# A change to a kernel

A Trainium2 kernel in raw Bass. Each change is traced through the code before it is run; then its result is given, and at the end why.

## The inputs

From the reference program:

~~~python
kernel_name = 'mk_xattn_seq_d2_seqx_r8_6b010e'
~~~

The reference program's inputs, by name, type and shape:

~~~text
x: float32 [64, 128, 160]
ctx_768: float32 [64, 77, 96]
L0_xattn_n1_g: float32 [160]
L0_xattn_n1_b: float32 [160]
L0_xattn_q1: float32 [160, 160]
L0_xattn_k1: float32 [160, 160]
L0_xattn_v1: float32 [160, 160]
L0_xattn_o1_w: float32 [160, 160]
L0_xattn_o1_b: float32 [160]
L0_xattn_n2_g: float32 [160]
L0_xattn_n2_b: float32 [160]
L0_xattn_q2: float32 [160, 160]
L0_xattn_k2: float32 [96, 160]
L0_xattn_v2: float32 [96, 160]
L0_xattn_o2_w: float32 [160, 160]
L0_xattn_o2_b: float32 [160]
L0_xattn_n3_g: float32 [160]
L0_xattn_n3_b: float32 [160]
L0_xattn_ff_w1: float32 [160, 1280]
L0_xattn_ff_b1: float32 [1280]
L0_xattn_ff_w2: float32 [640, 160]
L0_xattn_ff_b2: float32 [160]
L1_xattn_g1: float32 [160]
L1_xattn_be1: float32 [160]
L1_xattn_wq1: float32 [160, 1280]
L1_xattn_wk1: float32 [160, 1280]
L1_xattn_wv1: float32 [160, 1280]
L1_xattn_wo1: float32 [1280, 160]
L1_xattn_bo1: float32 [160]
L1_xattn_g2: float32 [160]
L1_xattn_be2: float32 [160]
L1_xattn_wq2: float32 [160, 1280]
L1_xattn_wk2: float32 [96, 1280]
L1_xattn_wv2: float32 [96, 1280]
L1_xattn_wo2: float32 [1280, 160]
L1_xattn_bo2: float32 [160]
L1_xattn_g3: float32 [160]
L1_xattn_be3: float32 [160]
L1_xattn_w_ff1: float32 [160, 1280]
L1_xattn_b_ff1: float32 [1280]
L1_xattn_w_ff2: float32 [640, 160]
L1_xattn_b_ff2: float32 [160]
~~~

## The kernel

This version passes the check below. Parts that the changes do not touch are left out, as marked.

~~~python
import numpy as np
import concourse.bass as bass
from concourse import mybir
from contextlib import ExitStack
F32 = mybir.dt.float32
F32R = mybir.dt.float32r
ALU = mybir.AluOpType
ACT = mybir.ActivationFunctionType
AX = mybir.AxisListType
P = 128
SEQS, TOK, D = 64, 128, 160
CTX_TOK, CTX_D = 77, 96
HEADS = 20
FF = 640
MAIN = 128
REM = D - MAIN
STACK = 3 * REM
GROUP = 4
GROUPS = HEADS // GROUP
PAIR = 2
PSTEPS = PAIR * GROUPS
QSTEPS = 2 * PSTEPS
PAIRS = SEQS // PAIR
# ... lines 24 to 29 stand in the diff
    return not isinstance(count, int) or count > 0
def address(engine, value):
    return value if isinstance(value, int) else engine.snap(value)
def clear(nc, semaphores):
    with nc.Block() as block:
        @block.sync
        def _(sp):
            for semaphore in semaphores:
                sp.sem_clear(semaphore)
class Machine:
    def __init__(self, nc):
        self.nc, self.stage_semaphores = nc, []
    def semaphore(self, ctx, name):
        self.stage_semaphores.append(ctx.enter_context(self.nc.semaphore(name)))
# ... lines 44 to 47 left out
class Norm:
    def __init__(self, m, ctx, tag, bank, done_reading):
        nc = m.nc
        sb = lambda name, shape, dt=F32: ctx.enter_context(nc.sbuf_tensor(f"{tag}_{name}", shape, dt))
        sem = lambda name: m.semaphore(ctx, f"{tag}_{name}")
        self.m, self.bank, self.done_reading = m, bank, done_reading
# ... lines 54 to 68 left out
        self.s_biased = sem("x_biased")
# ... lines 70 to 106 left out
    def gpsimd_bias(self, e, n, seq):
        nc, m = self.m.nc, self.m
        if due(n + 1):
            e.wait_ge(self.s_h, n + 1)
        nc.gpsimd.tensor_tensor(m.xpair(seq), m.xpair(seq), m.out_bias[:].unsqueeze(1).broadcast_to([P, PAIR, D]),
                                ALU.add).then_inc(self.s_biased, 1)
    def tensor_transpose(self, e, n):
# ... lines 114 to 121 left out
        for part in range(2):
            for a in range(PAIR):
                last = nc.tensor.transpose(self.bank[:, part * PAIR * P + a * P: part * PAIR * P + (a + 1) * P],
                                           self.h[:, a, part * P:(part + 1) * P], self.m.ident[:])
        last.then_inc(self.s_hT, 1)
    def scalar_affine(self, e, n, par, parts_used):
# ... lines 128 to 132 left out
        for part in range(2):
            nc.scalar.activation(self.y[:, part, :], self.bank[:, part * PAIR * P:(part + 1) * PAIR * P], ACT.Identity,
                                 bias=m.norm_cols[:, 2 * part + 1:2 * part + 2],
                                 scale=m.norm_cols[:, 2 * part:2 * part + 1]).then_inc(self.s_y, 1)
# ... lines 137 to 141 left out
        nc.scalar.copy(self.high[par][:], self.y[:, 0, :]).then_inc(self.s_high, 1)
        nc.scalar.copy(self.yhigh[:], self.y[:, 1, :]).then_inc(self.s_high, 1)
    def vector_split(self, e, n, par):
        nc, m = self.m.nc, self.m
        if due(n * 2 + 2):
            e.wait_ge(self.s_high, n * 2 + 2)
# ... lines 148 to 154 stand in the diff
        sem = lambda name: m.semaphore(ctx, f"{tag}_{name}")
        WIDE = 1280
        plain = [[sb(f"plain{i}{part}", [P, WIDE]) for part in range(2)] for i in range(len(jobs))]
        scaled = [sb(f"scaled{part}", [P, WIDE]) for part in range(2)]
        rem_high = sb("rem_high", [P, WIDE], F32R)
        s_load = [sem(f"load{i}") for i in range(len(jobs))]
        s_extra = sem("extra")
        s_x = sem("x_in")
        s_scaled = sem("scaled")
# ... lines 164 to 170 stand in the diff
        for i, (src, parts, cols, scale, thrice) in enumerate(jobs):
            for part in range(2 if src.shape[0] == D else 1):
                units.append((i, part, STACK if part else min(MAIN, src.shape[0]), thrice or scale != 1.0))
        @block.sync
        def _(sp):
            for i, (src, parts, cols, scale, thrice) in enumerate(jobs):
                rows = min(MAIN, src.shape[0])
                sp.dma_start(plain[i][0][0:rows, 0:cols], src[0:rows, :]).then_inc(s_load[i], 16)
                if src.shape[0] == D:
                    for c in range(3):
                        sp.dma_start(plain[i][1][c * REM:(c + 1) * REM, 0:cols], src[MAIN:D, :]).then_inc(s_load[i], 16)
            for dst, src in x_loads:
# ... lines 183 to 196 stand in the diff
            laid = rems = 0
            for u, (i, part, rows, first) in enumerate(units):
                src, (high, low, stack), cols, scale, thrice = jobs[i]
                wide = GROUPS * P if thrice else cols
                w = (scaled[part] if first else plain[i][part])[0:rows, 0:wide]
                laid += first
                if first:
                    act.wait_ge(s_scaled, laid)
                else:
                    act.wait_ge(s_load[i], 16 * (4 if src.shape[0] == D else 1))
                if part and rems:
                    act.wait_ge(s_rest, u - 1)
                rems += part
                nc.scalar.copy((rem_high if part else high)[0:rows, 0:wide], w).then_inc(s_high, 1)
            act.wait_ge(s_extra, 16 * len(extra_loads))
        @block.vector
        def _(dve):
            zeros = 0
            for u, (i, part, rows, first) in enumerate(units):
                src, (high, low, stack), cols, scale, thrice = jobs[i]
                wide = GROUPS * P if thrice else cols
                w = plain[i][part][0:rows, 0:cols]
                dve.wait_ge(s_load[i], 16 * (4 if src.shape[0] == D else 1))
                if first and u >= 2:
                    dve.wait_ge(s_rest, u - 1)
                if thrice:
                    t, dh = scaled[part][0:rows, 0:wide], cols // HEADS
                    nc.vector.memset(t, 0.0).then_inc(s_zero, 1)
                    zeros += 1
                    dve.wait_ge(s_zero, zeros)
                    nc.vector.tensor_scalar(
                        t.rearrange("p (h c) -> p h c", h=HEADS)[:, :, 0:3 * dh].rearrange("p h (c d) -> p h c d", c=3),
                        w.rearrange("p (h d) -> p h d", h=HEADS).unsqueeze(2).broadcast_to([rows, HEADS, 3, dh]),
                        scale, None, ALU.mult).then_inc(s_scaled, 1)
                    w = t
                elif first:
                    nc.vector.tensor_scalar(scaled[part][0:rows, 0:wide], w, scale, None, ALU.mult).then_inc(s_scaled, 1)
                    w = scaled[part][0:rows, 0:wide]
                dve.wait_ge(s_high, u + 1)
                if part:
                    nc.vector.scalar_tensor_tensor(
                        out=stack[0:rows, 0:wide], in0=rem_high[0:rows, 0:wide].bitcast(F32),
                        scalar=m.minus_last_row[0:rows, 0:1], in1=w, op0=ALU.mult, op1=ALU.add).then_inc(s_rest, 1)
                else:
                    nc.vector.tensor_tensor(low[0:rows, 0:wide], w, high[0:rows, 0:wide].bitcast(F32),
                                            ALU.subtract).then_inc(s_rest, 1)
def products(nc, out, pairs):
    for i, (stationary, moving) in enumerate(pairs):
        last = nc.tensor.matmul(out, stationary, moving, start=(i == 0), stop=(i == len(pairs) - 1))
    return last
def norm_loads(m, g, b, out_bias):
    loads = []
    for c, v in ((0, g), (1, b)):
        col = v.rearrange("(n a) -> n a", a=1)
# ... lines 251 to 254 left out
def attention(m, tag, dh, cross, g, b, wq, wk, wv, wo, bo, context, x_loads=()):
    nc = m.nc
    small = dh < 32
    NK = CTX_TOK if cross else TOK
    TILES = GROUPS if small else HEADS * dh // P
# ... lines 260 to 277 stand in the diff
        bank = lambda name: ctx.enter_context(nc.psum_tensor(f"{tag}_{name}_bank", [P, 512], F32))
        packed = small or cross
        scores_banks = ctx.enter_context(nc.psum_tensor(f"{tag}_scores_banks", [P, 2, 512], F32))
        SCORES_LAG = 1 if packed else 0
        def head_scores(k, j):
# ... lines 283 to 288 stand in the diff
        if small:
            qstack = [sb(f"qstack{i}", [P, TILES, PAIR * P], F32R) for i in range(2)]
            kstack = sb("kstack", [P, TILES, PAIR * NK], F32R)
            kblocks = [sb(f"kblocks{i}", [P, TILES, PAIR, GROUP * NK], F32R) for i in range(2)]
# ... lines 293 to 307 stand in the diff
            ctx_low = [sb(f"ctx_low{i}", [P, PAIR * NK], F32R) for i in range(2)]
        s_ctx = [sem(f"ctx_in{i}") for i in range(2)]
        s_ctxT = sem("ctxT")
        s_scores = sem("scores")
        s_negmax = sem("negmax_ready")
        s_exp = sem("exp")
        s_rsums = sem("rsums_ready")
        s_probs = sem("probs_ready")
# ... lines 316 to 321 stand in the diff
        s_qkproj = sem("qkproj")
        s_qkhigh = sem("qkhigh")
        s_qk = sem("qk_ready")
        s_kblocks = [sem(f"kblocks{i}_ready") for i in range(2)]
# ... lines 326 to 332 stand in the diff
        number = lambda q, k: q * QSTEPS + k
        pair_of = lambda q, k: q * 2 + k // PSTEPS
        seq_of = lambda q, k: q * 4 + k // GROUPS
        def tile_at(q, k):
            s = k % PSTEPS
            if not live(pair_of(q, k) + 1, PAIRS):
                return None
            return s, (k // PSTEPS + 1) % 2, (pair_of(q, k) + 1) * PSTEPS + s
        def chunk_at(q, k):
            s = k % PSTEPS
# ... lines 343 to 361 stand in the diff
            def step(q, k):
                n, ahead = number(q, k), pair_of(q, k) + 2
                if cross and k % PSTEPS == 0 and live(ahead, PAIRS):
                    par = (k // PSTEPS) % 2
                    source = context(address(sp, q * 4 + 2 * (k // PSTEPS) + 4))
                    if due(ahead - 1):
                        sp.wait_ge(s_ctxT, ahead - 1)
                    sp.dma_start(ctx_in[par][0:NK, :, :], source).then_inc(s_ctx[par], 16)
                if small and k % PSTEPS == GROUPS and live(ahead - 1, PAIRS):
                    par = (k // PSTEPS + 1) % 2
                    if isinstance(n, int) and n < 0:
                        sp.wait_ge(s_zero, len(zeroed))
                    if due((ahead - 1) * PSTEPS + GROUPS):
                        sp.wait_ge(s_qk, (ahead - 1) * PSTEPS + GROUPS)
                    for j in range(GROUP):
                        rows = slice(32 * j, 32 * j + 32)
                        sp.dma_start(kblocks[par][rows, :, :, j * NK:(j + 1) * NK].bitcast(F32),
                                     kstack[rows, :, :].bitcast(F32).rearrange("p t (a k) -> p t a k", a=PAIR)).then_inc(s_kblocks[par], 16)
            run(sp, step)
        @block.gpsimd
# ... lines 382 to 394 stand in the diff
                    nc.gpsimd.tensor_tensor(probs[i][:], probs[i][:], rsums[i][:].unsqueeze(2).broadcast_to([P, GROUP, NK]),
                                            ALU.mult).then_inc(s_probs, 1)
            run(pool, step)
        @block.scalar
        def _(act):
            def step(q, k):
                n, s, ahead = number(q, k), k % PSTEPS, pair_of(q, k) + 2
                tile = tile_at(q, k)
                if tile and small:
# ... lines 404 to 409 left out
                    nc.scalar.copy(qk_high[t % 2][:, 0:width], qk_bank[:, 0:width]).then_inc(s_qkhigh, 1)
                if live(n, STEPS):
                    i = k % 4
                    if due(n + 1):
                        act.wait_ge(s_negmax, n + 1)
# ... lines 415 to 422 stand in the diff
                    if due(r + 1):
                        act.wait_ge(s_qkproj, r + 1)
                    if due(n):
                        act.wait_ge(s_scores, n)
                    if cross:
                        if isinstance(n, int) and n < 0:
                            act.wait_ge(s_zero, len(zeroed))
                        nc.scalar.copy(qk[par][:, t, 0:PAIR * P], qk_bank[:, 0:PAIR * P])
                        for half in range(2):
                            rows = slice(half * dh, (half + 1) * dh)
                            last = nc.scalar.copy(
                                qk[par][rows, t, PAIR * P:].rearrange("p (a b k) -> p a b k", a=PAIR, b=2)[:, :, half, :],
                                qk_bank[rows, PAIR * P:PAIR * P + PAIR * NK].rearrange("p (a k) -> p a k", a=PAIR))
# ... lines 436 to 448 stand in the diff
                    if due(r + 1):
                        act.wait_ge(s_vproj, r + 1)
                    if due((pair_of(q, k) - 1) * PSTEPS + (a + 1) * GROUPS):
# ... lines 452 to 458 stand in the diff
                        nc.scalar.copy(v[slot][0:NK, c * GROUP:(c + 1) * GROUP, :],
                                       v_bank[0:NK, 0:VCH].rearrange("p (h d) -> p h d", h=GROUP)).then_inc(s_v, 1)
                if s == 4 and live(ahead, PAIRS):
                    norm.scalar_affine(act, ahead, (k // PSTEPS) % 2, (s_vproj, (ahead - 1) * VN))
                if cross and s == 6 and live(ahead, PAIRS):
# ... lines 464 to 466 left out
                    if due((ahead - 1) * VN):
                        act.wait_ge(s_vproj, (ahead - 1) * VN)
                    nc.scalar.copy(ctx_high[par][0:CTX_D, :], h_bank[0:CTX_D, 0:PAIR * NK]).then_inc(s_ctx_high, 1)
            run(act, step)
        @block.vector
        def _(dve):
            def step(q, k):
                n, s, ahead = number(q, k), k % PSTEPS, pair_of(q, k) + 2
                seq_ahead = q * 4 + 2 * (k // PSTEPS) + 4
                if s == 1 and live(ahead, PAIRS):
                    norm.wait_stats(dve, ahead)
                if live(n, STEPS):
                    if due(n + 1):
                        dve.wait_ge(s_scores, n + 1)
                    if due(n - 3):
                        dve.wait_ge(s_exp, n - 3)
                    if packed:
                        heads, best = scores_banks[:, k % 2, 0:GROUP * NK].rearrange("p (h k) -> p h k", h=GROUP), negmax[k % 4][:]
                    else:
                        heads = scores_banks[:, :, 0:2 * NK].rearrange("p b (c k) -> p b c k", c=2)
                        best = negmax[k % 4][:].rearrange("p (c b) -> p b c", b=2)
# ... lines 488 to 494 stand in the diff
                    if due(n - 4):
                        dve.wait_ge(s_probs, n - 4)
                    nc.vector.reciprocal(rsums[i][:], sums[i][:]).then_inc(s_rsums, 1)
                tile = tile_at(q, k)
                if tile and small:
# ... lines 500 to 502 left out
                    if s == 0:
                        if due(16 * GROUP * half(q, k)):
                            dve.wait_ge(s_kblocks[(par + 1) % 2], 16 * GROUP * half(q, k))
                    width = PAIR * NK if t < GROUPS else PAIR * P
                    stack, minus = (kstack, m.minus_last8) if t < GROUPS else (qstack[par], m.minus_low8)
# ... lines 508 to 534 stand in the diff
                    norm.vector_stats(dve, ahead, seq_ahead)
                if s == 2 and live(ahead, PAIRS):
                    norm.vector_h(dve, ahead, seq_ahead)
# ... lines 538 to 545 left out
            def half(q, k):
# ... lines 547 to 549 left out
        def _(pe):
            def step(q, k):
# ... lines 552 to 577 left out
                if tile:
# ... lines 579 to 590 left out
                    if not small or t >= GROUPS:
                        last = products(nc, qk_bank[:, 0:PAIR * P],
# ... lines 593 to 597 left out
                    elif cross:
                        ch, cl = ctx_high[tpar][0:CTX_D, :], ctx_low[tpar][0:CTX_D, :]
                        last = products(nc, kout, [(kh[0:CTX_D, cols], ch), (kh[0:CTX_D, cols], cl), (kl[0:CTX_D, cols], ch)])
# ... lines 601 to 613 stand in the diff
                    ca, c, slot, r = chunk
# ... lines 615 to 620 stand in the diff
                        tok = slice(ca * NK, (ca + 1) * NK)
                        ch, cl = ctx_high[tpar][0:CTX_D, tok], ctx_low[tpar][0:CTX_D, tok]
                        last = products(nc, v_bank[0:NK, 0:VCH],
                                        [(ch, vh[0:CTX_D, cols]), (ch, vl[0:CTX_D, cols]), (cl, vh[0:CTX_D, cols])])
                    else:
                        tok = slice(ca * P, (ca + 1) * P)
                        hh, hl, hs = norm.high[tpar][:, tok], norm.low[tpar][:, tok], norm.stack[tpar][0:STACK, tok]
# ... lines 628 to 658 stand in the diff
                    norm.tensor_transpose(pe, ahead)
                if cross and s == 6 and live(ahead, PAIRS):
                    cpar = (k // PSTEPS) % 2
                    if due(ahead * 2 + 2):
                        pe.wait_ge(norm.s_y, ahead * 2 + 2)
                    pe.wait_ge(s_ctx[cpar], (q + (k // PSTEPS + 2) // 2 + 1) * 16 if cpar == 0 else (q + (k // PSTEPS + 1) // 2 + 1) * 16)
                    for b2 in range(PAIR):
                        last = nc.tensor.transpose(h_bank[0:CTX_D, b2 * NK:(b2 + 1) * NK], ctx_in[cpar][0:NK, b2, :], m.ident[0:NK, 0:NK])
                    last.then_inc(s_ctxT, 1)
            run(pe, step)
def feed_forward(m, tag, gelu, g, b, w1, b1, w2, b2, out=None):
    nc = m.nc
    TILES = FF // P
    bias1 = m.bias1
    loads = norm_loads(m, g, b, b2)
# ... lines 674 to 676 left out
    with ExitStack() as ctx:
        sb = lambda name, shape, dt=F32: ctx.enter_context(nc.sbuf_tensor(f"{tag}_{name}", shape, dt))
        sem = lambda name: m.semaphore(ctx, f"{tag}_{name}")
        bank = lambda name: ctx.enter_context(nc.psum_tensor(f"{tag}_{name}_bank", [P, 512], F32))
        up_bank = [bank(f"up{i}") for i in range(2)]
        y_bank = [[bank(f"y{i}{a}") for a in range(PAIR)] for i in range(2)]
        h_bank = bank("h")
        s_never = sem("unused")
        norm = Norm(m, ctx, tag, h_bank, lambda n: (s_never, 0))
# ... lines 686 to 691 left out
        s_resid = sem("resid")
        s_store = sem("store")
        ctx.callback(m.end_stage)
        block = ctx.enter_context(nc.Block())
        BODY = 2 * TILES
        number = lambda q, k: q * BODY + k
# ... lines 698 to 704 stand in the diff
                    step(q, k)
            for k in range(BODY + 4):
                step(QUADS - 1, k)
        @block.sync
        def _(sp):
            if out is None:
                return
            def step(q, k):
                n = number(q, k)
                if (k - 3) % TILES == TILES - 1 and live(n - 3, TOTAL):
                    seq = address(sp, q * 4 + 2 * ((k - 3) // TILES))
                    if due(pair_of(q, k - 3) + 1):
                        sp.wait_ge(s_resid, pair_of(q, k - 3) + 1)
                    sp.dma_start(out[bass.ds(seq, PAIR), :, :].rearrange("s p d -> p s d"), m.xpair(seq)).then_inc(s_store, 16)
            run(sp, step)
            sp.wait_ge(s_store, 16 * PAIRS)
# ... lines 721 to 732 stand in the diff
            def step(q, k):
                n, s, ahead = number(q, k), k % TILES, pair_of(q, k) + 1
                if live(n, TOTAL):
                    if due(n + 1):
                        act.wait_ge(s_up, n + 1)
                    if due(n - 1):
# ... lines 739 to 752 stand in the diff
                    if due(n + 1):
                        dve.wait_ge(s_gate, n + 1)
                    if due(n - 1):
                        dve.wait_ge(s_down, n - 1)
                    nc.vector.scalar_tensor_tensor(out=act_t[k % 2][:], in0=up_bank[k % 2][:, 0:PAIR * P],
                                                   scalar=bias1[:, s:s + 1], in1=gate[k % 2][:], op0=ALU.add,
                                                   op1=ALU.mult).then_inc(s_hidden, 1)
                if (k - 3) % TILES == TILES - 1 and live(n - 3, TOTAL):
                    seq, ypar = q * 4 + 2 * ((k - 3) // TILES), ((k - 3) // TILES) % 2
                    if due(n - 2):
                        dve.wait_ge(s_down, n - 2)
                    if due(pair_of(q, k - 3) + 1):
                        dve.wait_ge(norm.s_biased, pair_of(q, k - 3) + 1)
                    for a in range(PAIR):
                        xt = m.xs(seq, a)
                        last = nc.vector.tensor_tensor(xt, y_bank[ypar][a][:, 0:D], xt, ALU.add)
                    last.then_inc(s_resid, 1)
                if live(ahead, PAIRS):
                    if s == 0:
# ... lines 772 to 780 stand in the diff
            def step(q, k):
                n, s, ahead = number(q, k), k % TILES, pair_of(q, k) + 1
                par = (k // TILES) % 2
                if live(n, TOTAL):
                    if s == 0:
                        pe.wait_ge(norm.s_split, pair_of(q, k) + 1)
# ... lines 787 to 790 left out
                    for half in range(2):
                        cols = slice(half * FF + s * P, half * FF + (s + 1) * P)
                        last = products(nc, up_bank[k % 2][:, half * PAIR * P:(half + 1) * PAIR * P],
                                        [(wh[:, cols], hh), (wh[:, cols], hl), (wl[:, cols], hh), (ws[0:STACK, cols], hs)])
                    last.then_inc(s_up, 1)
                if live(n - 2, TOTAL):
# ... lines 797 to 799 left out
                    if t == 0:
                        if due(pair_of(q, k - 2) - 1):
                            pe.wait_ge(s_resid, pair_of(q, k - 2) - 1)
                    for a in range(PAIR):
# ... lines 804 to 810 stand in the diff
    m = Machine(nc)
    with ExitStack() as ctx:
        sb = lambda name, shape, dt=F32: ctx.enter_context(nc.sbuf_tensor(name, shape, dt))
        m.x = sb("x_tokens", [P, SEQS * D])
        m.wparts = [[sb(f"w{i}_{part}", [P, 1280], F32R) for part in ("high", "low", "stack")] for i in range(3)]
        m.wo = sb("w_out", [P, 10, D])
# ... lines 817 to 819 left out
        m.ident = sb("ident", [P, P])
# ... lines 821 to 836 left out
            def _(pool):
                made = [0]
                def link(instruction):
                    made[0] += 1
                    instruction.then_inc(s_pool, 1)
                    pool.wait_ge(s_pool, made[0])
                link(nc.gpsimd.memset(m.ident[:], 0.0))
                link(nc.gpsimd.affine_select(out=m.ident[:], in_=m.ident[:], compare_op=ALU.not_equal, fill=1.0, base=0,
                                             pattern=[[-1, P]], channel_multiplier=1))
                link(nc.gpsimd.memset(m.minus_half[:], -0.5))
                link(nc.gpsimd.memset(m.eps[:], EPS))
                for tile, row in ((m.minus_low_row, 1), (m.minus_last_row, 2)):
                    link(nc.gpsimd.memset(tile[:], 0.0))
                    link(nc.gpsimd.memset(tile[row * REM:(row + 1) * REM, :], -1.0))
                link(nc.gpsimd.memset(band[:], -1.0))
                for i in range(2):
                    lo = 8 * (i + 1)
                    link(nc.gpsimd.affine_select(out=band[:, i, :], in_=band[:, i, :], compare_op=ALU.is_ge, fill=0.0, base=-lo,
                                                 pattern=[[-32, GROUP]], channel_multiplier=1))
                    link(nc.gpsimd.affine_select(out=band[:, i, :], in_=band[:, i, :], compare_op=ALU.is_ge, fill=0.0,
                                                 base=lo + 7, pattern=[[32, GROUP]], channel_multiplier=-1))
            @block.vector
            def _(dve):
                dve.wait_ge(s_pool, 13)
                for i, tile in enumerate((m.minus_low8, m.minus_last8)):
                    nc.vector.tensor_reduce(out=tile[:], in_=band[:, i, :], axis=AX.X, op=ALU.add)
        x_in, c_in = A["x"], A["ctx_768"]
        context = lambda seq: c_in[bass.ds(seq, PAIR), :, :].rearrange("s p d -> p s d")
        CH = 4
        x_loads = [(m.x[:, i * CH * D:(i + 1) * CH * D].rearrange("p (s d) -> p s d", d=D),
                    x_in[i * CH:(i + 1) * CH, :, :].rearrange("s p d -> p s d")) for i in range(SEQS // CH)]
# ... lines 868 to 888 left out
~~~

## The check

Each version is built for the chip and then run in the instruction-level simulator with its race detector on. The run must end, and the outputs must be finite and agree with the reference within bounds. A version can fail by a data race, a semaphore race, a deadlock, NaN or inf, wrong values, a read of memory that it has not written, or a refusal by the build. The simulator fills memory that was never written with NaN and refuses most reads of bytes that still belong to an earlier tile.

## Change 1, to the kernel above

~~~diff
--- before.py
+++ after.py
@@ -24,6 +24,7 @@
 QUADS = SEQS // (2 * PAIR)
 STEPS = SEQS * GROUPS
 EPS = 1e-5
+MOVES = (1, 3)
 def live(value, total):
     return not isinstance(value, int) or 0 <= value < total
 def due(count):
@@ -148,7 +149,7 @@
         nc.vector.tensor_tensor(self.low[par][:], self.y[:, 0, :], self.high[par][:].bitcast(F32), ALU.subtract)
         nc.vector.scalar_tensor_tensor(out=self.stack[par][:], in0=self.yhigh[:].bitcast(F32), scalar=m.minus_low_row[:, 0:1],
                                        in1=self.y[:, 1, :], op0=ALU.mult, op1=ALU.add).then_inc(self.s_split, 1)
-def prepare_weights(m, tag, jobs, extra_loads, fills=(), x_loads=()):
+def prepare_weights(m, tag, jobs, extra_loads, x_loads=()):
     nc = m.nc
     with ExitStack() as ctx:
         sb = lambda name, shape, dt=F32: ctx.enter_context(nc.sbuf_tensor(f"{tag}_{name}", shape, dt))
@@ -164,7 +165,6 @@
         s_high = sem("high")
         s_rest = sem("rest")
         s_zero = sem("zero")
-        s_fill = sem("fill")
         ctx.callback(m.end_stage)
         block = ctx.enter_context(nc.Block())
         units = []
@@ -183,14 +183,8 @@
                 sp.dma_start(dst, src).then_inc(s_x, 16)
             if x_loads:
                 sp.wait_ge(s_x, 16 * len(x_loads))
-        @block.gpsimd
-        def _(pool):
-            for dst in fills:
-                nc.gpsimd.memset(dst, 0.0).then_inc(s_fill, 1)
         @block.scalar
         def _(act):
-            if fills:
-                act.wait_ge(s_fill, len(fills))
             with nc.allow_non_contiguous_dma(reason="small parameters, one value per partition"):
                 for dst, src in extra_loads:
                     act.dma_start(dst, src).then_inc(s_extra, 16)
@@ -260,18 +254,14 @@
     inner = HEADS * dh
     scale = float(dh) ** -0.5
     VCH = inner if small else inner // GROUPS
-    KD = CTX_D if cross else MAIN
     wo_tiles = m.wo[:, 0:TILES, :]
     loads = norm_loads(m, g, b, bo)
-    fills = []
     if small:
-        fills.append(wo_tiles)
-        for j in range(GROUP):
-            loads.append((m.wo[32 * j:32 * j + dh, 0:TILES, :], wo.rearrange("(g j d) n -> j d g n", g=GROUPS, j=GROUP)[j]))
+        loads += [(m.wo[0:MAIN, 0, :], wo[0:MAIN, :]), (m.wo[P - REM:P, 1, :], wo[MAIN:D, :])]
     else:
         loads.append((wo_tiles, wo.rearrange("(t p) n -> p t n", p=P)))
     prepare_weights(m, tag + "w", [(wq, m.wparts[0], inner, scale, small), (wk, m.wparts[1], inner, 1.0, small),
-                                   (wv, m.wparts[2], inner, 1.0, False)], loads, fills, x_loads)
+                                   (wv, m.wparts[2], inner, 1.0, False)], loads, x_loads)
     with ExitStack() as ctx:
         sb = lambda name, shape, dt=F32: ctx.enter_context(nc.sbuf_tensor(f"{tag}_{name}", shape, dt))
         sem = lambda name: m.semaphore(ctx, f"{tag}_{name}")
@@ -283,6 +273,9 @@
             bank, col = (k % 2, j * NK) if packed else (j % 2, (j // 2) * NK)
             return scores_banks[:, bank, col:col + NK]
         pt_bank, out_bank, qk_bank, v_bank, y_bank, h_bank = (bank(x) for x in ("pt", "out", "qk", "v", "y", "h"))
+        out_banks, flips = (out_bank, v_bank), y_bank[:, 2 * P:4 * P]
+        if small:
+            v_bank = y_bank
         s_ctx_high = sem("ctx_high")
         s_ctx_split = sem("ctx_split")
         norm = Norm(m, ctx, tag, h_bank, (lambda n: (s_ctx_split, n)) if cross else (lambda n: (s_ctx_split, 0)))
@@ -293,15 +286,19 @@
             qk_high = [sb(f"qk_high{i}", [P, 512], F32R) for i in range(2)]
         else:
             qk = [sb(f"qk{i}", [P, TILES, PAIR * P + PAIR * NK * (2 if cross else 1)]) for i in range(2)]
-        VW = 32 if small else dh
+        VW = dh + 1 if small else dh
+        T_LAG, V_LAG, Y_LAG = (2, 3, 6) if small else (3, 4, 5)
         v = [sb(f"v{i}", [P, HEADS, VW]) for i in range(4)]
         probs = [sb(f"probs{i}", [P, GROUP, NK]) for i in range(4)]
         negmax = [sb(f"negmax{i}", [P, GROUP]) for i in range(4)]
         sums = [sb(f"sums{i}", [P, GROUP]) for i in range(4)]
         rsums = [sb(f"rsums{i}", [P, GROUP]) for i in range(4)]
         probsT = [sb(f"probsT{i}", [P, GROUP, P]) for i in range(2)]
-        OT = 1 if small else 2
+        OT = 2
         outT = [sb(f"outT{i}", [P, OT * P]) for i in range(2)]
+        if small:
+            heads_out = sb("heads_out", [P, HEADS, dh])
+            out_rsums = sb("out_rsums", [P, HEADS, 1])
         if cross:
             ctx_in = [sb(f"ctx_in{i}", [P, PAIR, CTX_D]) for i in range(2)]
             ctx_high = [sb(f"ctx_high{i}", [P, PAIR * NK], F32R) for i in range(2)]
@@ -316,6 +313,8 @@
         s_pt = sem("pt")
         s_probsT = sem("probsT_ready")
         s_out = sem("heads_out")
+        s_divided = sem("divided")
+        s_outflip = sem("outflip")
         s_outT = sem("outT_ready")
         s_wo = sem("wo")
         s_resid = sem("resid")
@@ -326,7 +325,8 @@
         s_vproj = sem("vproj")
         s_v = sem("v_ready")
         s_zero = sem("zeroed")
-        zeroed = [t[:] for t in kblocks + v] if small else [t[:, :, PAIR * P:] for t in qk] if cross else []
+        zeroed = [t[:] for t in kblocks] if small else [t[:, :, PAIR * P:] for t in qk] if cross else []
+        s_ones = sem("ones")
         VN = PAIR if small else PSTEPS
         ctx.callback(m.end_stage)
         block = ctx.enter_context(nc.Block())
@@ -343,19 +343,23 @@
             if not live(pair_of(q, k) + 1, PAIRS):
                 return None
             if small:
-                if s not in (GROUPS, GROUPS + 1):
+                if s not in (GROUPS + 2, GROUPS + 3):
                     return None
-                a, c = s - GROUPS, 0
+                a, c = s - GROUPS - 2, 0
             else:
                 a, c = s // GROUPS, s % GROUPS
             return a, c, (2 * (k // PSTEPS + 1) + a) % 4, (pair_of(q, k) + 1) * VN + (a if small else s)
+        def scalar_moves(k):
+            return small and k % GROUPS in MOVES
+        def gathered_at(k):
+            return out_banks[(k // GROUPS) % 2][:, 0:HEADS * VW].rearrange("p (h d) -> p h d", d=VW)
         def run(engine, step):
             for k in range(-2 * PSTEPS, QSTEPS):
                 step(0, k)
             with engine.Fori(1, QUADS - 1) as q:
                 for k in range(QSTEPS):
                     step(q, k)
-            for k in range(QSTEPS + 5):
+            for k in range(QSTEPS + 7):
                 step(QUADS - 1, k)
         @block.sync
         def _(sp):
@@ -382,13 +386,16 @@
         def _(pool):
             for t in zeroed:
                 nc.gpsimd.memset(t.bitcast(F32) if t.dtype == F32R else t, 0.0).then_inc(s_zero, 1)
+            if small:
+                for t in v:
+                    nc.gpsimd.memset(t[:], 1.0).then_inc(s_ones, 1)
             def step(q, k):
                 n, s, ahead = number(q, k), k % PSTEPS, pair_of(q, k) + 2
                 if s == 1 and live(ahead, PAIRS):
                     norm.gpsimd_rstd(pool, ahead)
                 if s == 3 and live(ahead, PAIRS):
                     norm.gpsimd_bias(pool, ahead, q * 4 + 2 * (k // PSTEPS) + 4)
-                if live(n - 1, STEPS):
+                if not small and live(n - 1, STEPS):
                     i = (k - 1) % 4
                     if due(n):
                         pool.wait_ge(s_rsums, n)
@@ -415,8 +422,12 @@
                     if due(n - 3):
                         act.wait_ge(s_pt, n - 3)
                     for j in range(GROUP):
-                        last = nc.scalar.activation(probs[i][:, j, :], head_scores(k, j), ACT.Exp,
-                                                    bias=negmax[i][:, j:j + 1], scale=1.0, accum_out=sums[i][:, j:j + 1])
+                        if small:
+                            last = nc.scalar.activation(probs[i][:, j, :], head_scores(k, j), ACT.Exp,
+                                                        bias=negmax[i][:, j:j + 1], scale=1.0)
+                        else:
+                            last = nc.scalar.activation(probs[i][:, j, :], head_scores(k, j), ACT.Exp,
+                                                        bias=negmax[i][:, j:j + 1], scale=1.0, accum_out=sums[i][:, j:j + 1])
                     last.then_inc(s_exp, 1)
                 if tile and not small:
                     t, par, r = tile
@@ -436,13 +447,20 @@
                         last.then_inc(s_qk, 1)
                     else:
                         nc.scalar.copy(qk[par][:, t, :], qk_bank[:, :]).then_inc(s_qk, 1)
-                if small and live(n - 3, STEPS):
-                    i = (k - 3) % 2
-                    if due(n - 2):
-                        act.wait_ge(s_out, n - 2)
-                    if due(n - 4):
-                        act.wait_ge(s_wo, n - 4)
-                    nc.scalar.copy(outT[i][:], out_bank[:, 0:OT * P]).then_inc(s_outT, 1)
+                if scalar_moves(k - T_LAG) and live(n - T_LAG, STEPS):
+                    if due(n - T_LAG + 1):
+                        act.wait_ge(s_pt, n - T_LAG + 1)
+                    if due(n - T_LAG - 1):
+                        act.wait_ge(s_out, n - T_LAG - 1)
+                    nc.scalar.copy(probsT[(k - T_LAG) % 2][0:NK, :, :], pt_bank[0:NK, :].rearrange("p (h k) -> p h k", h=GROUP))\
+                        .then_inc(s_probsT, 1)
+                if small and live(n - 5, STEPS) and (k - 5) % GROUPS == GROUPS - 1:
+                    seq = seq_of(q, k - 5)
+                    if due(seq + 1):
+                        act.wait_ge(s_outflip, seq + 1)
+                    if due(seq - 1):
+                        act.wait_ge(s_wo, seq - 1)
+                    nc.scalar.copy(outT[((k - 5) // GROUPS) % 2][:], flips).then_inc(s_outT, 1)
                 chunk = chunk_at(q, k)
                 if chunk:
                     a, c, slot, r = chunk
@@ -452,7 +470,7 @@
                         act.wait_ge(s_out, (pair_of(q, k) - 1) * PSTEPS + (a + 1) * GROUPS)
                     if small:
                         if isinstance(n, int) and n < 0:
-                            act.wait_ge(s_zero, len(zeroed))
+                            act.wait_ge(s_ones, len(v))
                         nc.scalar.copy(v[slot][0:NK, :, 0:dh], v_bank[0:NK, 0:inner].rearrange("p (h d) -> p h d", h=HEADS))\
                             .then_inc(s_v, 1)
                     else:
@@ -488,7 +506,7 @@
                     nc.vector.tensor_reduce(out=best, in_=heads, axis=AX.X, op=ALU.max, negate=True).then_inc(s_negmax, 1)
                 if s == 1 and live(ahead, PAIRS):
                     norm.vector_moments(dve, ahead)
-                if live(n - 1, STEPS):
+                if not small and live(n - 1, STEPS):
                     i = (k - 1) % 4
                     if due(n):
                         dve.wait_ge(s_exp, n)
@@ -508,27 +526,43 @@
                     nc.vector.scalar_tensor_tensor(out=stack[:, t % GROUPS, :], in0=qk_high[t % 2][:, 0:width].bitcast(F32),
                                                    scalar=minus[:, 0:1], in1=qk_bank[:, 0:width], op0=ALU.mult,
                                                    op1=ALU.add).then_inc(s_qk, 1)
-                if live(n - 2, STEPS):
-                    i = k % 2
-                    if due(n - 1):
-                        dve.wait_ge(s_pt, n - 1)
+                if small and live(n - V_LAG, STEPS) and (k - V_LAG) % GROUPS == GROUPS - 1:
+                    seq = seq_of(q, k - V_LAG)
+                    if due(n - V_LAG + 1):
+                        dve.wait_ge(s_out, n - V_LAG + 1)
+                    if due(seq):
+                        dve.wait_ge(s_divided, seq)
+                    nc.vector.reciprocal(out_rsums[:], gathered_at(k - V_LAG)[:, :, dh:VW]).then_inc(s_rsums, 1)
+                if not scalar_moves(k - T_LAG) and live(n - T_LAG, STEPS):
+                    i = (k - T_LAG) % 2
+                    if due(n - T_LAG + 1):
+                        dve.wait_ge(s_pt, n - T_LAG + 1)
+                    if due(n - T_LAG - 1):
+                        dve.wait_ge(s_out, n - T_LAG - 1)
+                    nc.vector.tensor_copy(probsT[i][0:NK, :, :], pt_bank[0:NK, :].rearrange("p (h k) -> p h k", h=GROUP))\
+                        .then_inc(s_probsT, 1)
+                if not small and live(n - 4, STEPS):
+                    i = (k - 4) % 2
                     if due(n - 3):
                         dve.wait_ge(s_out, n - 3)
-                    nc.vector.tensor_copy(probsT[i][0:NK, :, :], pt_bank[0:NK, :].rearrange("p (h k) -> p h k", h=GROUP))\
-                        .then_inc(s_probsT, 1)
-                if not small and live(n - 3, STEPS):
-                    i = (k - 3) % 2
-                    if due(n - 2):
-                        dve.wait_ge(s_out, n - 2)
-                    if due(n - 4):
-                        dve.wait_ge(s_wo, n - 4)
+                    if due(n - 5):
+                        dve.wait_ge(s_wo, n - 5)
                     nc.vector.tensor_copy(outT[i][:], out_bank[:, 0:OT * P]).then_inc(s_outT, 1)
-                if live(n - 4, STEPS) and (k - 4) % GROUPS == GROUPS - 1:
-                    seq = seq_of(q, k - 4)
-                    if due(n - 3):
-                        dve.wait_ge(s_wo, n - 3)
-                    if due(pair_of(q, k - 4) + 1):
-                        dve.wait_ge(norm.s_biased, pair_of(q, k - 4) + 1)
+                if small and live(n - 4, STEPS) and (k - 4) % GROUPS == GROUPS - 1:
+                    seq, gathered = seq_of(q, k - 4), gathered_at(k - 4)
+                    if due(seq + 1):
+                        dve.wait_ge(s_rsums, seq + 1)
+                    if due(seq):
+                        dve.wait_ge(s_outflip, seq)
+                    nc.vector.tensor_tensor(heads_out[:], gathered[:, :, 0:dh], out_rsums[:].broadcast_to([P, HEADS, dh]),
+                                            ALU.mult).then_inc(s_divided, 1)
+                if live(n - Y_LAG, STEPS) and (k - Y_LAG) % GROUPS == GROUPS - 1:
+                    seq = seq_of(q, k - Y_LAG)
+                    done = seq + 1 if small else n - Y_LAG + 1
+                    if due(done):
+                        dve.wait_ge(s_wo, done)
+                    if due(pair_of(q, k - Y_LAG) + 1):
+                        dve.wait_ge(norm.s_biased, pair_of(q, k - Y_LAG) + 1)
                     xt = m.x1(seq)
                     nc.vector.tensor_tensor(xt, y_bank[:, 0:D], xt, ALU.add).then_inc(s_resid, 1)
                 if s == 0 and live(ahead, PAIRS):
@@ -601,13 +635,13 @@
                     else:
                         last = products(nc, kout, [(kh[:, cols], hh), (kh[:, cols], hl), (kl[:, cols], hh), (ks[0:STACK, cols], hs)])
                     last.then_inc(s_qkproj, 1)
-                if live(n - 2, STEPS):
-                    if due(n - 1):
-                        pe.wait_ge(s_probs, n - 1)
-                    if due(n - 2):
-                        pe.wait_ge(s_probsT, n - 2)
+                if live(n - T_LAG, STEPS):
+                    if due(n - T_LAG + 1):
+                        pe.wait_ge(s_exp if small else s_probs, n - T_LAG + 1)
+                    if due(n - T_LAG):
+                        pe.wait_ge(s_probsT, n - T_LAG)
                     for j in range(GROUP):
-                        last = nc.tensor.transpose(pt_bank[0:NK, j * P:(j + 1) * P], probs[(k - 2) % 4][:, j, :], m.ident[:])
+                        last = nc.tensor.transpose(pt_bank[0:NK, j * P:(j + 1) * P], probs[(k - T_LAG) % 4][:, j, :], m.ident[:])
                     last.then_inc(s_pt, 1)
                 chunk = chunk_at(q, k)
                 if chunk:
@@ -615,6 +649,8 @@
                     tpar = (k // PSTEPS + 1) % 2
                     if due(r):
                         pe.wait_ge(s_v, r)
+                    if small and due(2 * pair_of(q, k)):
+                        pe.wait_ge(s_resid, 2 * pair_of(q, k))
                     cols = slice(c * VCH, (c + 1) * VCH)
                     vh, vl, vs = m.wparts[2]
                     if cross:
@@ -628,31 +664,57 @@
                         last = products(nc, v_bank[:, 0:VCH],
                                         [(hh, vh[:, cols]), (hh, vl[:, cols]), (hl, vh[:, cols]), (hs, vs[0:STACK, cols])])
                     last.then_inc(s_vproj, 1)
-                if live(n - 3, STEPS):
-                    if due(n - 2):
-                        pe.wait_ge(s_probsT, n - 2)
+                if small and live(n - V_LAG, STEPS):
+                    g3, slot, gathered = (k - V_LAG) % GROUPS, ((k - V_LAG) // GROUPS) % 4, gathered_at(k - V_LAG)
+                    if due(n - V_LAG + 1):
+                        pe.wait_ge(s_probsT, n - V_LAG + 1)
+                    if g3 == 0:
+                        if due(seq_of(q, k - V_LAG) - 1):
+                            pe.wait_ge(s_divided, seq_of(q, k - V_LAG) - 1)
+                        pe.wait_ge(s_v, seq_of(q, k - V_LAG) + 1)
+                    for j in range(GROUP):
+                        last = nc.tensor.matmul(gathered[:, g3 * GROUP + j, :], probsT[(k - V_LAG) % 2][0:NK, j, :],
+                                                v[slot][0:NK, g3 * GROUP + j, :], start=True, stop=True)
+                    last.then_inc(s_out, 1)
+                if small and live(n - 5, STEPS) and (k - 5) % GROUPS == GROUPS - 1:
+                    seq = seq_of(q, k - 5)
+                    if due(seq + 1):
+                        pe.wait_ge(s_divided, seq + 1)
+                    if due(seq):
+                        pe.wait_ge(s_resid, seq)
+                    if s == PSTEPS - 1 and live(pair_of(q, k) + 1, PAIRS):
+                        pe.wait_ge(s_v, (pair_of(q, k) + 2) * VN)
+                    flat = heads_out[:].rearrange("p h d -> p (h d)")
+                    nc.tensor.transpose(flips[:, 0:P], flat[:, 0:MAIN], m.ident[:])
+                    nc.tensor.transpose(flips[:, P:2 * P], flat[:, REM:D], m.ident[:]).then_inc(s_outflip, 1)
+                if small and live(n - 6, STEPS) and (k - 6) % GROUPS == GROUPS - 1:
+                    seq, flat = seq_of(q, k - 6), outT[((k - 6) // GROUPS) % 2]
+                    if due(seq + 1):
+                        pe.wait_ge(s_outT, seq + 1)
+                    products(nc, y_bank[:, 0:D], [(flat[:, 0:P], m.wo[:, 0, :]), (flat[P - REM:P, P:2 * P], m.wo[P - REM:P, 1, :])])\
+                        .then_inc(s_wo, 1)
+                if not small and live(n - V_LAG, STEPS):
                     if due(n - 3):
-                        pe.wait_ge(s_outT, n - 3)
-                    g3, slot = (k - 3) % GROUPS, ((k - 3) // GROUPS) % 4
+                        pe.wait_ge(s_probsT, n - 3)
+                    if due(n - 4):
+                        pe.wait_ge(s_outT, n - 4)
+                    g3, slot = (k - 4) % GROUPS, ((k - 4) // GROUPS) % 4
                     if g3 == 0:
-                        if small:
-                            pe.wait_ge(s_v, seq_of(q, k - 3) + 1)
-                        else:
-                            pe.wait_ge(s_v, (seq_of(q, k - 3) + 1) * GROUPS)
+                        pe.wait_ge(s_v, (seq_of(q, k - 4) + 1) * GROUPS)
                     for j in range(GROUP):
-                        rows, col = (32 * j, 0) if small else (dh * (j % 2), j // 2)
+                        rows, col = dh * (j % 2), j // 2
                         last = nc.tensor.matmul(out_bank[rows:rows + VW, col * P:(col + 1) * P], v[slot][0:NK, g3 * GROUP + j, :],
-                                                probsT[(k - 3) % 2][0:NK, j, :], start=True, stop=True)
+                                                probsT[(k - 4) % 2][0:NK, j, :], start=True, stop=True)
                     last.then_inc(s_out, 1)
-                if live(n - 4, STEPS):
-                    g4 = (k - 4) % GROUPS
-                    if due(n - 3):
-                        pe.wait_ge(s_outT, n - 3)
+                if not small and live(n - 5, STEPS):
+                    g4 = (k - 5) % GROUPS
+                    if due(n - 4):
+                        pe.wait_ge(s_outT, n - 4)
                     if g4 == 0:
-                        if due(seq_of(q, k - 4)):
-                            pe.wait_ge(s_resid, seq_of(q, k - 4))
+                        if due(seq_of(q, k - 5)):
+                            pe.wait_ge(s_resid, seq_of(q, k - 5))
                     for t in range(OT):
-                        last = nc.tensor.matmul(y_bank[:, 0:D], outT[(k - 4) % 2][:, t * P:(t + 1) * P], m.wo[:, g4 * OT + t, :],
+                        last = nc.tensor.matmul(y_bank[:, 0:D], outT[(k - 5) % 2][:, t * P:(t + 1) * P], m.wo[:, g4 * OT + t, :],
                                                 start=(g4 == 0 and t == 0), stop=(g4 == GROUPS - 1 and t == OT - 1))
                     last.then_inc(s_wo, 1)
                 if s == 4 and live(ahead, PAIRS):
@@ -698,7 +760,7 @@
         pair_of = lambda q, k: q * 2 + k // TILES
         TOTAL = PAIRS * TILES
         def run(engine, step):
-            for k in range(-TILES, BODY):
+            for k in range(-2 * TILES, BODY):
                 step(0, k)
             with engine.Fori(1, QUADS - 1) as q:
                 for k in range(BODY):
@@ -721,12 +783,12 @@
         @block.gpsimd
         def _(pool):
             def step(q, k):
-                s, ahead = k % TILES, pair_of(q, k) + 1
+                s, ahead = k % TILES, pair_of(q, k) + 2
                 if live(ahead, PAIRS):
                     if s == 1:
                         norm.gpsimd_rstd(pool, ahead)
-                    if s == 2:
-                        norm.gpsimd_bias(pool, ahead, q * 4 + 2 * (k // TILES) + 2)
+                    if s == 4:
+                        norm.gpsimd_bias(pool, ahead, q * 4 + 2 * (k // TILES) + 4)
             run(pool, step)
         @block.scalar
         def _(act):
@@ -739,14 +801,14 @@
                         act.wait_ge(s_hidden, n - 1)
                     nc.scalar.activation(gate[k % 2][:], up_bank[k % 2][:, PAIR * P:], gelu,
                                          bias=bias1[:, TILES + s:TILES + s + 1], scale=1.0).then_inc(s_gate, 1)
-                if s == 2 and live(ahead, PAIRS):
+                if s == 1 and live(ahead, PAIRS):
                     norm.scalar_affine(act, ahead, (k // TILES + 1) % 2, (s_up, (ahead - 1) * TILES))
             run(act, step)
         @block.vector
         def _(dve):
             def step(q, k):
-                n, s, ahead = number(q, k), k % TILES, pair_of(q, k) + 1
-                seq_ahead = q * 4 + 2 * (k // TILES) + 2
+                n, s, ahead = number(q, k), k % TILES, pair_of(q, k) + 2
+                seq_ahead = q * 4 + 2 * (k // TILES) + 4
                 if s == 1 and live(ahead, PAIRS):
                     norm.wait_stats(dve, ahead)
                 if live(n, TOTAL):
@@ -772,9 +834,10 @@
                         norm.vector_stats(dve, ahead, seq_ahead)
                     if s == 1:
                         norm.vector_moments(dve, ahead)
+                    if s == 3:
                         norm.vector_h(dve, ahead, seq_ahead)
-                    if s == 3:
-                        norm.vector_split(dve, ahead, (k // TILES + 1) % 2)
+                if s == 2 and live(ahead - 1, PAIRS):
+                    norm.vector_split(dve, ahead - 1, (k // TILES + 1) % 2)
             run(dve, step)
         @block.tensor
         def _(pe):
@@ -804,7 +867,7 @@
                         last = nc.tensor.matmul(y_bank[ypar][a][:, 0:D], act_t[k % 2][:, a * P:(a + 1) * P], m.wo[:, t, :],
                                                 start=(t == 0), stop=(t == TILES - 1))
                     last.then_inc(s_down, 1)
-                if s == 2 and live(ahead, PAIRS):
+                if s == 0 and live(ahead, PAIRS):
                     norm.tensor_transpose(pe, ahead)
             run(pe, step)
 def build(nc, A, out):
~~~

### Trace

1. The hunks, in order.
- `MOVES = (1, 3)`: steps whose `probsT` copy moves to ScalarE.
- `prepare_weights` loses `fills`, `s_fill`, the Pool memsets and ACT's wait on them.
- `KD` is removed; small `m.wo` loads become tile 0 (rows 0:128) and tile 1 (partitions 96:128).
- `out_banks`, `flips = y_bank[:, 256:512]`; small sets `v_bank = y_bank`.
- `VW = dh + 1`, new lags, `heads_out`, `out_rsums`, `s_divided`, `s_outflip`, `s_ones`.
- Small chunks move to s = 7, 8; the tail grows to `QSTEPS + 7`.
- Pool fills `v` with 1.0 and drops the small normalisation.
- ACT: Exp without `accum_out`, moved copy, `flips` copy.
- DVE: reciprocal, divide, residual at `Y_LAG`.
- PE: gather matmuls, flips, output product; non-small lags grow by one.
- Feed-forward: the norm runs two pairs ahead.

Constants: GROUPS 5, PSTEPS 10, QSTEPS 20, QUADS 16, STEPS 320, small dh 8, VW 9.

2. Removed fill and `KD`. The small product reads `m.wo[:, 0, :]` and `m.wo[P - REM:P, 1, :]`, the two regions loaded, so no zero fill is needed; `act.wait_ge(s_extra, ...)` stays. The printed projections use `CTX_D`; some projection lines are left out.

3. Shapes. `gathered_at` spans 180 fp32 columns, inside one bank. `flat[:, REM:D]` is columns 32:160; transposed, partitions 96:128 hold features 128:160, matching `wo[MAIN:D]`. Both operands start at partition 96, which the Trainium skill, TensorE: Matmul & The Clock Gate, lists as a tile position. Column 8 of `v` keeps 1.0, since the copy writes `0:dh` after `act.wait_ge(s_ones, 4)`. DVE's new instructions take one PSUM input each.

4. Small `y_bank` users, for the pair whose steps begin at n0 = 10p. Sequence m's last step is 5m+4. Flip: PE step 5m+9; ACT copy: same step; output product: PE step 5m+10; residual: DVE step 5m+10. So flips fall at s = 4, 9, products and residuals at s = 0, 5, and v projections at s = 7, 8.

5. Flip against earlier readers. The flip of m waits `s_resid >= m`, so residual m-1 is complete; it followed `s_wo >= m`, which followed `s_outT >= m`, the copy out of `flips`. At s = 9 it also waits `s_v >= (p+2)*2`, covering both v copies from s = 7, 8. At s = 4 of pair p+1 that earlier wait already stands in PE's stream. The flips are closed.

6. V projection against the residual. For p = 1, PE step 17 writes `v_bank[:, 0:160]`, which is `y_bank[:, 0:160]`. The residual at DVE step 15 is for m = 1: `seq_of(0, 9)` = 1, raising `s_resid` to 2. PE waits `s_resid >= 2 * pair_of` = 2. In general step 10p+5 gives m = 2p-1, count 2p; the wait matches. For p = 0 the first residual comes at step 10, after the projections at 7, 8. Step 8's projection waits `s_v >= r` with r = 2(p+1)+1, the copy of step 7. The product at 10p+10 follows the flip's `s_v` wait at 10p+9 and `s_outT`. This line closes too.

7. Gather banks. Sequence m writes bank m%2 at steps 5m+3..5m+7 after `s_divided >= m-1`, the divide of m-2 on the same bank. The reciprocal at DVE 5m+7 waits `s_out >= 5m+5`; the divide at 5m+8 waits `s_rsums >= m+1` and `s_outflip >= m`. The next reciprocal waits `s_divided >= m+1` before overwriting `out_rsums`. The first gather of m waits `s_v >= m+1`: sequence 2 needs `s_v >= 3` at step 13, copied at ACT step 7. Negative k: `(k // GROUPS) % 2` stays consistent because 20/5 = 4 is even. All matmuls there are single groups, so cleared bits cost nothing.

8. `v` slot reuse. ACT at step 10p+7+a overwrites the slot of sequence 2p-2+a, after `s_out >= (p-1)*10 + (a+1)*5`, the last gather of that sequence. That increment comes from PE step 10p-3+5a, earlier, so no cycle forms.

9. `s_probsT` from two engines. Could a count be met by the wrong increment? Copy t waits `s_pt >= t+1`; transpose t waits `s_probsT >= t`. Copies therefore form a chain and the count t+1 means copy t. Both engines wait `s_out >= t-1` before reusing `probsT[t%2]`. Transpose t reads `probs` after `s_exp >= t+1`; Exp n waits `s_pt >= n-3`, freeing slot n-4.

10. Deadlock in the small stage? PE step n: transpose n-2 needs copy n-3 (step n-1); gather n-3 the same. Flip at 5m+9 needs the divide (DVE 5m+8) and residual m-1 (DVE 5m+5). ACT 5m+9 needs the flip from the same PE step; at s = 9 that needs ACT's step 8 copy. Each of these waits points backward or at an earlier PE position. Tail: m = 63 residual at step 325; the loop reaches 300+26 = 326.

11. Non-small stage. Transpose n-3 waits `s_probs >= n-2`, raised at Pool step n-2. Exp n waits `s_pt >= n-3`, transpose n-4 at PE step n-1. Does PE step n-1 depend on ACT step n? Its scores waits are left out; its printed waits reach only older steps. Pool's multiply of step n-1 uses slot (n-1)%4, last read by transpose n-5, which Exp n-1 waited on, followed by `s_rsums`. Gather n-4 waits `s_probsT >= n-3` and `s_outT >= n-4`; `outT[i]` is reused after `s_wo >= n-5`, product n-6. The v copy of chunk (a, c) at step 10p+5a+c waits `s_out >= 10p-5+5a`, raised at PE step 10p-2+5a, earlier than the copy.

12. Feed-forward. For pair A: stats at step 5(A-2), moments and rstd at +1, h at +3, bias at +4; transpose at 5(A-1), affine at +1, split at +2 with parity `(k // TILES + 1) % 2` unchanged. The prologue from k = -10 reaches A = 0 at `pair_of` = -2. Stats of A+1 at DVE step 5(A-1) come after h of A at 5A-7. h of A+1 at 5A-2 overwrites `self.h` after the transpose of A at PE 5A-5; the Norm waits guarding that are left out, and attention runs the same order of calls two pairs ahead. Bias waits `s_h >= n+1`; the residual of pair A waits `s_biased >= A+1`. Affine of A waits `s_up >= (A-1)*5`; split writes `low` and `stack` after `s_high`, which follows that wait.

13. Weighing. No printed line leaves an access unordered, and no wait cycle appears. The riskiest new access is the v projection into `y_bank[:, 0:160]` against the residual read, closed by `pe.wait_ge(s_resid, 2 * pair_of(q, k))`, with the flip closed by the `s_v` wait at s = 9. Remaining doubt lies in the mixed row tiles of the output product in one bank and in the left-out Norm waits. The forecast is a pass.

Verdict before the run: it passes the check (chance of passing: 62 in 100).

### Result

The version passed the check.

## Why change 1 passed

A near version failed with a data race:

~~~text
PsumBankConflict: PSUM bank conflict (core 0): DVE READ(a0_out_bank) and the earlier PE WRITE(a0_out_bank) both use PSUM bank 3, partitions 0-31, and nothing orders them: the earlier instruction is PE instruction #165 and engine DVE is only synchronized with PE instructions through #157.
Prior Instruction I-2300 :  PE Matmult out=[dt.float32@a0_out_bank_set+207:[[512, 128], [1, 9]]] in=[dt.float32@a0_v1_set+27:[[180, 128], [1, 9]], dt.float32@a0_probsT1_set+384:[[512, 128], [1, 128]]] start_tensor_calc=True stop_tensor_calc=True tile_size=(128, 128) tile_position=(0, 0)  update:S[a0_heads_out]++1
[cut]
~~~

From that version to this one (the hunks that bear on the fault; 3 others are left out):

~~~diff
--- before.py
+++ after.py
@@ -274,4 +274,7 @@
             return scores_banks[:, bank, col:col + NK]
         pt_bank, out_bank, qk_bank, v_bank, y_bank, h_bank = (bank(x) for x in ("pt", "out", "qk", "v", "y", "h"))
+        out_banks, flips = (out_bank, v_bank), y_bank[:, 2 * P:4 * P]
+        if small:
+            v_bank = y_bank
         s_ctx_high = sem("ctx_high")
         s_ctx_split = sem("ctx_split")
@@ -350,7 +352,6 @@
         def scalar_moves(k):
             return small and k % GROUPS in MOVES
-        def out_half(k):
-            half = ((k // GROUPS) % 2) * HEADS * VW
-            return out_bank[:, half:half + HEADS * VW].rearrange("p (h d) -> p h d", d=VW)
+        def gathered_at(k):
+            return out_banks[(k // GROUPS) % 2][:, 0:HEADS * VW].rearrange("p (h d) -> p h d", d=VW)
         def run(engine, step):
             for k in range(-2 * PSTEPS, QSTEPS):
@@ -532,5 +533,5 @@
                     if due(seq):
                         dve.wait_ge(s_divided, seq)
-                    nc.vector.reciprocal(out_rsums[:], out_half(k - V_LAG)[:, :, dh:VW]).then_inc(s_rsums, 1)
+                    nc.vector.reciprocal(out_rsums[:], gathered_at(k - V_LAG)[:, :, dh:VW]).then_inc(s_rsums, 1)
                 if not scalar_moves(k - T_LAG) and live(n - T_LAG, STEPS):
                     i = (k - T_LAG) % 2
@@ -549,5 +550,5 @@
                     nc.vector.tensor_copy(outT[i][:], out_bank[:, 0:OT * P]).then_inc(s_outT, 1)
                 if small and live(n - 4, STEPS) and (k - 4) % GROUPS == GROUPS - 1:
-                    seq, gathered = seq_of(q, k - 4), out_half(k - 4)
+                    seq, gathered = seq_of(q, k - 4), gathered_at(k - 4)
                     if due(seq + 1):
                         dve.wait_ge(s_rsums, seq + 1)
@@ -649,4 +650,6 @@
                     if due(r):
                         pe.wait_ge(s_v, r)
+                    if small and due(2 * pair_of(q, k)):
+                        pe.wait_ge(s_resid, 2 * pair_of(q, k))
                     cols = slice(c * VCH, (c + 1) * VCH)
                     vh, vl, vs = m.wparts[2]
@@ -663,5 +666,5 @@
                     last.then_inc(s_vproj, 1)
                 if small and live(n - V_LAG, STEPS):
-                    g3, slot, gathered = (k - V_LAG) % GROUPS, ((k - V_LAG) // GROUPS) % 4, out_half(k - V_LAG)
+                    g3, slot, gathered = (k - V_LAG) % GROUPS, ((k - V_LAG) // GROUPS) % 4, gathered_at(k - V_LAG)
                     if due(n - V_LAG + 1):
                         pe.wait_ge(s_probsT, n - V_LAG + 1)
@@ -679,15 +682,15 @@
                         pe.wait_ge(s_divided, seq + 1)
                     if due(seq):
-                        pe.wait_ge(s_outT, seq)
+                        pe.wait_ge(s_resid, seq)
+                    if s == PSTEPS - 1 and live(pair_of(q, k) + 1, PAIRS):
+                        pe.wait_ge(s_v, (pair_of(q, k) + 2) * VN)
                     flat = heads_out[:].rearrange("p h d -> p (h d)")
                     nc.tensor.transpose(flips[:, 0:P], flat[:, 0:MAIN], m.ident[:])
-                    nc.tensor.transpose(flips[0:REM, P:2 * P], flat[:, MAIN:D], m.ident[:]).then_inc(s_outflip, 1)
+                    nc.tensor.transpose(flips[:, P:2 * P], flat[:, REM:D], m.ident[:]).then_inc(s_outflip, 1)
                 if small and live(n - 6, STEPS) and (k - 6) % GROUPS == GROUPS - 1:
                     seq, flat = seq_of(q, k - 6), outT[((k - 6) // GROUPS) % 2]
                     if due(seq + 1):
                         pe.wait_ge(s_outT, seq + 1)
-                    if due(seq):
-                        pe.wait_ge(s_resid, seq)
-                    products(nc, y_bank[:, 0:D], [(flat[:, 0:P], m.wo[:, 0, :]), (flat[0:REM, P:2 * P], m.wo[0:REM, 1, :])])\
+                    products(nc, y_bank[:, 0:D], [(flat[:, 0:P], m.wo[:, 0, :]), (flat[P - REM:P, P:2 * P], m.wo[P - REM:P, 1, :])])\
                         .then_inc(s_wo, 1)
                 if not small and live(n - V_LAG, STEPS):
~~~

The weakest place is the gather output. The rule is in the Trainium skill, PSUM — Partial Sum Buffer, and the message agrees with it: two engines on one bank × quadrant need ordering even at disjoint columns.

The near version's `out_half` kept both parities in `out_bank`, columns 0:180 and 180:360. I-2300 writes `a0_out_bank_set+207`, which is 180 + 27: head 3 of an odd sequence, reading `a0_v1_set+27`, likely sequence 1's first gather at step 8. DVE's read is likely sequence 0's reciprocal (step 7) or divide (step 8); the text is cut. Of the gathers, DVE waits only for `s_out >= 5`, which is sequence 0's, and PE's `s_divided` wait covers sequence m-2, not m-1.

Here `gathered_at` picks `out_banks[(k // GROUPS) % 2]`, so neighbouring sequences use different banks. A bank returns only after `pe.wait_ge(s_divided, seq_of(q, k - V_LAG) - 1)`.

The second bank is freed by `v_bank = y_bank`. That sharing is ordered by `pe.wait_ge(s_resid, 2 * pair_of(q, k))` before the projection, and by `pe.wait_ge(s_resid, seq)` and `pe.wait_ge(s_v, (pair_of(q, k) + 2) * VN)` before the flips.

The trace in hindsight. Step 7 decided it, with "writes bank m%2" and the `s_divided >= m-1` wait, though it left unsaid that DVE's divide of m can overlap the first gathers of m+1 and is safe through the bank split alone. Step 13 ranked the v projection above that place. Steps 5 and 6 closed the `y_bank` sharing.

Steps 2, 10, 11 and 12 rested on left-out lines (projections, scores waits, Norm waits); step 12 also leaned on attention's call order. The pass settles these for the simulator. The doubt about the output product's mixed row tiles in one bank stays open for the chip: not run.

To carry over. When a PSUM result is double-buffered between TensorE and a reader on another engine, check that the two buffers lie in different banks rather than different columns of one bank. Where a bank is freed for that by merging other users, find the wait between each pair of merged users.
